# A change to a kernel

A Trainium2 kernel in raw Bass. Each change is traced through the code before it is run; then its result is given, and at the end why.

## The inputs

From the reference program:

~~~python
kernel_name = 'mk_gnn_preln_d4_gnn_r32_75fcd3'
~~~

The reference program's inputs, by name, type and shape:

~~~text
x: float32 [3125, 128]
src: int32 [100000]
dst: int32 [100000]
edge_type_16: int32 [100000]
edge_weight: float32 [100000]
L0_gnn_beta: float32 [1]
L0_gnn_eps: float32 [1]
L1_gnn_W1: float32 [128, 128]
L1_gnn_att_src1: float32 [4, 32]
L1_gnn_att_dst1: float32 [4, 32]
L1_gnn_b1: float32 [128]
L1_gnn_W2: float32 [128, 128]
L1_gnn_att_src2: float32 [4, 32]
L1_gnn_att_dst2: float32 [4, 32]
L1_gnn_b2: float32 [128]
L2_gnn_W: float32 [3, 128, 128]
L2_gnn_b: float32 [3, 128]
L2_gnn_gamma: float32 [3, 128]
L2_gnn_beta: float32 [3, 128]
L3_gnn_rel_weights: float32 [16, 128, 128]
L3_gnn_w_lin: float32 [128, 128]
L3_gnn_b_lin: float32 [128]
~~~

## The kernel

This version passes the check below. Parts that the changes do not touch are left out, as marked.

~~~python
from contextlib import ExitStack, contextmanager
import concourse.bass as bass
from concourse import mybir
FP32 = mybir.dt.float32
I32 = mybir.dt.int32
BF16 = mybir.dt.bfloat16
ALU = mybir.AluOpType
ACT = mybir.ActivationFunctionType
AX = mybir.AxisListType
P = 128
N_NODES, D = 3125, 128
N_EDGES = 100000
NT = -(-N_NODES // P)
NPAD = NT * P
LAST_ROWS = N_NODES - (NT - 1) * P
NC_ = -(-N_EDGES // P)
FULL_CHUNKS = N_EDGES // P
TAIL = N_EDGES - FULL_CHUNKS * P
CB = -(-NC_ // P)
NPAIRS = NC_ + NT - 1
G = 4
R = 4
U = R * G
B = 8
BITS = 12
BIT = 2.0 ** 50
ITERS = -(-NPAIRS // U)
NPP = CB * P
NPAIRS_PAD = ITERS * U
# ... lines 30 to 36 left out
NCELLS = NT * NT
NCH = -(-(NC_ + NCELLS) // P) * P
# ... lines 39 to 41 left out
NOWHERE = 1 << 20
WIDE = 5
SEGS = NT // WIDE
# ... lines 45 to 48 left out
    def __init__(self, eng, sem, base=0):
        self.eng, self.sem, self.n, self.base = eng, sem, 0, base
# ... lines 51 to 63 left out
        def sb(name, shape, dt=FP32):
            return ctx.enter_context(nc.sbuf_tensor(f"{name}_{nc.next_id()}", shape, dt))
        def ps(name, shape, dt=FP32):
            return ctx.enter_context(nc.psum_tensor(f"{name}_{nc.next_id()}", shape, dt))
        def sem(name, for_pool_dma=False):
            s = nc.alloc_semaphore(f"{name}_{nc.next_id()}")
            if not for_pool_dma:
                sems.append(s)
            return s
# ... lines 73 to 77 left out
def at(i, n=1):
    return bass.ds(i, n)
def setup(nc, a, m):
    with phase(nc) as (sb, ps, sem, block_):
        raw = [sb(f"raw{k}", [P, CB, P], I32) for k in range(3)]
        w_raw = sb("w_raw", [P, CB, P])
        rec = sb("rec", [P, CB, 4, P])
        ev = sb("ev", [P, CB, P])
        bit, bits = sb("bit", [P, CB, P], I32), sb("bits", [P, BITS, CB, P], BF16)
        values = sb("values", [P, 3, CB, P], BF16)
        rec_pair = sb("rec_pair", [P, CB, 4 * P])
        ends = sb("ends", [1, NC_ - 1], I32)
        end_tile = sb("end_tile", [1, NC_ - 1], I32)
# ... lines 91 to 94 left out
        chunk_i = sb("chunk_i", [P, CB], I32)
# ... lines 96 to 98 left out
        tile_i = sb("tile_i", [P, CB], I32)
        scratch = m.h[:, :, :].rearrange("p t f -> p (t f)")
        tile_all_i = sb("tile_all_i", [P, NPP], I32)
        tile_first = scratch[0:1, NPP:2 * NPP]
        keys_all, below = scratch[:, 2 * NPP:2 * NPP + NC_ - 1], sb("below", [P, NC_ - 1])
        tile_row = sb("tile_row", [1, NPP], I32)
        hi_i = sb("hi_i", [P, NPP], I32)
# ... lines 106 to 110 left out
        word, near, own = sb("word", [1, 1 + NPP // G]), sb("near", [1, NPP // G]), sb("own", [1, NPP // G])
        lo_i, lo_b, lo_ready = sb("lo_i", [P, CB, P], I32), sb("lo_b", [P, CB, P], BF16), sem("lo_ready")
# ... lines 113 to 118 left out
        def _(pool):
            kw = dict(allow_small_or_imprecise_dtypes=True)
            nc.gpsimd.iota(m.iota[:, :], [[1, P]], 0, 0, **kw).then_inc(made, 1)
            nc.gpsimd.iota(m.pcol[:, :], [[0, 1]], 0, 1, **kw).then_inc(made, 1)
            nc.gpsimd.iota(jcol[:, :], [[P, CB]], 0, 1, **kw).then_inc(made, 1)
            nc.gpsimd.iota(chunk_no[:, :], [[1, NC_ - 1]], 0, 0, **kw).then_inc(made, 1)
# ... lines 125 to 130 left out
            for b in range(CB):
                pool.indirect_dma_start(rec_pair[:, b, :], None, m.rec_dram[:, :],
                                        bass.IndirectOffsetOnAxis(ap=chunk_i[:, b:b + 1], axis=0)).then_inc(recs_in, 16)
        @block.sync
        def _(sp):
# ... lines 136 to 148 left out
            sp.dma_start(m.rec_dram.rearrange("(b c) k -> c b k", c=P), rec[:, :, :, :].rearrange("p b k e -> p b (k e)")).then_inc(stored, 16)
# ... lines 150 to 155 left out
            for dram, tile, n in ((m.bits_dram, bits, BITS), (m.values_dram, values, 3)):
                for k in range(n):
                    sp.dma_start(dram[k, :].rearrange("(b c e) -> c b e", c=P, e=P), tile[:, k, :, :]).then_inc(stored, 16)
# ... lines 159 to 162 left out
        def _(dve):
# ... lines 164 to 171 left out
            v.tensor_scalar(m.ident[:, :], m.iota[:, :], m.pcol[:, 0:1], None, ALU.is_equal)
# ... lines 173 to 179 left out
            step(v.tensor_copy(rec[:, :, 0, :], raw[0][:, :, :]))
            step(v.tensor_copy(rec[:, :, 1, :], raw[1][:, :, :]))
            step(v.tensor_copy(rec[:, :, 2, :], w_raw[:, :, :]))
            step(v.tensor_copy(rec[:, :, 3, :], raw[2][:, :, :]))
            step(v.tensor_scalar(ev[:, :, :], w_raw[:, :, :], m.beta[:, 0:1], None, ALU.mult))
            v.scalar_tensor_tensor(rec[:, :, 3, :], rec[:, :, 3, :], float(NPAD), rec[:, :, 0, :], ALU.mult, ALU.add).then_inc(rec_ready, 1)
# ... lines 186 to 189 left out
            step(v.tensor_tensor(tile_f[:, :], jcol[:, :], chunk_f[:, :], ALU.subtract))
            step(v.tensor_scalar(tile_128[:, :], tile_f[:, :], float(P), None, ALU.mult))
            step(v.tensor_scalar(tile_cap[:, :], tile_f[:, :], float(NT - 1), None, ALU.min))
# ... lines 193 to 200 left out
            for k in range(1, G):
                step(v.tensor_tensor(own[:, :], tile_first[:, k::G], tile_first[:, 0::G], ALU.subtract))
# ... lines 203 to 205 left out
            step(v.tensor_scalar(own[:, :], tile_first[:, 0::G], float(D), None, ALU.mult))
# ... lines 207 to 213 left out
            for b in range(CB):
                last = v.tensor_scalar(rec_pair[:, b, P:2 * P], rec_pair[:, b, P:2 * P], tile_128[:, b:b + 1], None, ALU.subtract)
# ... lines 216 to 235 left out
            step(v.scalar_tensor_tensor(m.lo_col[:, :], m.hi_col[:, :], -float(P), m.src_col[:, :], ALU.mult, ALU.add))
        @block.tensor
        def _(pe):
            pe.wait_ge(local, 1)
            pe.wait_ge(rec_ready, 1)
            for b in range(CB):
# ... lines 242 to 248 left out
                nc.tensor.transpose(psum[:, 1, 0, :], rec[:, b, 0, :], m.ident[:, :])
                nc.tensor.transpose(psum[:, 1, 1, :], ev[:, b, :], m.ident[:, :]).then_inc(turned, 1)
def source_softmax(nc, m):
    blocks = -(-NC_ // B)
    blocks += blocks % 2
    assert blocks * B <= NPP
    W2 = 2 * NT
    with phase(nc) as (sb, ps, sem, block_):
# ... lines 257 to 261 left out
        same = sb("same", [P, 2, B, P], BF16)
        mx, below, ex, mates, per_mate, share = (sb(n, [P, 2, B]) for n in ("mx", "below", "ex", "mates", "per_mate", "share"))
        hi1 = sb("hi1", [P, 2, B, NT])
        moved = sb("moved", [P, 2, B, 3 * NT])
# ... lines 266 to 280 left out
        hi_pair_i, hi_pair = sb("hi_pair_i", [P, NPAIRS_PAD], I32), sb("hi_pair", [P, NPAIRS_PAD])
        of_tile, chosen = sb("of_tile", [P, 2, B, NT]), sb("chosen", [P, 2, B, 3, NT])
        top_pair = sb("top_pair", [P, NPAIRS_PAD])
        row_in = [sem("row_in0"), sem("row_in1")]
        high, laid_out, told, chose, picked, lowered, shared_out = (sem(n) for n in ("high", "laid_out", "told", "chose", "picked", "lowered", "shared_out"))
        rounds = NPAIRS_PAD // B
# ... lines 287 to 290 left out
        def _(pool):
            sort_edges(nc, m, pool, moved_on)
            pool.wait_ge(table_out, 16)
            for j in range(EARLY * LOAD):
                pool.indirect_dma_start(early_row(m, j), None, m.l0_dram[:, :],
                                        bass.IndirectOffsetOnAxis(ap=m.src_pair[:, j:j + 1], axis=0)).then_inc(ahead, 16)
# ... lines 297 to 322 left out
        def _(dve):
# ... lines 324 to 331 left out
            def place(n, b):
                v.tensor_tensor(onehot[:, b, :, :], mid(m.iota[:, :], B), bc(m.lo_col[:, at(n * B, B)], P), ALU.is_equal)
            def begin(n, b):
                cols = at(n * B, B)
                v.tensor_tensor(hi1[:, b, :, :], mid(m.iota[:, 0:NT], B), bc(m.hi_col[:, cols], NT), ALU.is_equal)
# ... lines 337 to 339 left out
                v.tensor_tensor(below[:, b, :], m.ev_col[:, cols], mx[:, b, :], ALU.subtract).then_inc(gap1, 1)
            def complete(n, b):
                dve.wait_ge(exp1, n + 1)
                v.reciprocal(per_mate[:, b, :], mates[:, b, :]).then_inc(shared, 1)
                v.tensor_copy(moved[:, b, :, W2:], hi1[:, b, :, :])
                dve.wait_ge(shared, n * 2 + 1)
                v.tensor_tensor(share[:, b, :], mx[:, b, :], per_mate[:, b, :], ALU.mult).then_inc(shared, 1)
                v.tensor_tensor(moved[:, b, :, 0:NT], hi1[:, b, :, :], bc(ex[:, b, :], NT), ALU.mult)
                dve.wait_ge(shared, n * 2 + 2)
                v.tensor_tensor(moved[:, b, :, NT:W2], hi1[:, b, :, :], bc(share[:, b, :], NT), ALU.mult).then_inc(ready, 1)
            place(0, 0)
            begin(0, 0)
            complete(0, 0)
            place(1, 1)
            begin(1, 1)
            for blk in range(blocks):
# ... lines 356 to 367 left out
                v.tensor_tensor(gap[:, 0:B, :], chunk_max[:, :, :], mid(new_max[:, :], B), ALU.subtract)
                v.tensor_tensor(gap[:, B, :], m.seg_max[:, :], new_max[:, :], ALU.subtract).then_inc(gap2, 1)
                if blk + 2 < blocks:
                    place(blk + 2, b)
# ... lines 372 to 383 left out
            step(v.tensor_scalar(hi_pair_i[:, :], m.src_pair[:, 0:NPAIRS_PAD], 7, None, ALU.arith_shift_right))
# ... lines 385 to 395 left out
            for n in range(rounds):
# ... lines 397 to 399 left out
                v.tensor_scalar(turned[:, n % 2, :], lo_row[n % 2][:, :], m.pcol[:, 0:1], None, ALU.is_equal).then_inc(laid_out, 1)
                if n:
                    choose(n - 1)
                v.tensor_tensor(of_tile[:, n % 2, :, :], mid(m.iota[:, 0:NT], B), bc(hi_pair[:, n * B:(n + 1) * B], NT), ALU.is_equal).then_inc(high, 1)
# ... lines 404 to 408 left out
            v.tensor_tensor(top_pair[:, :], m.ev_pair[:, 0:NPAIRS_PAD], top_pair[:, :], ALU.subtract).then_inc(lowered, 1)
# ... lines 410 to 428 left out
        def _(pe):
# ... lines 430 to 438 left out
                last.then_inc(laid, 1)
            def move(n, b):
                pe.wait_ge(ready, n + 1)
                for u in range(B):
                    last = nc.tensor.matmul(psum[:, b, u, 0:3 * NT], onehot[:, b, u, :], moved[:, b, u, :], start=True, stop=True)
                last.then_inc(summed, 1)
            pe.wait_ge(made, 1)
            lay(0, 48)
            lay(1, 48)
            for n in range(blocks):
                pe.wait_ge(exp1, n + 1)
                if n + 2 < blocks:
                    lay(n % 2, 48 * ((n + 2) // 2 + 1))
                move(n, n % 2)
            for n in range(rounds):
                pe.wait_ge(laid_out, n + 1)
                if n >= 2:
                    pe.wait_ge(chose, n - 1)
                for u in range(B):
                    last = nc.tensor.matmul(psum[:, n % 2, u, 0:3 * NT], turned[:, n % 2, u * P:(u + 1) * P],
                                            max_parts[:, :, :].rearrange("p k t -> p (k t)"), start=True, stop=True)
                last.then_inc(told, 1)
HEAD = 64
def cells(nc, m):
    KB = NCH // P
    with phase(nc) as (sb, ps, sem, block_):
        tile_all_i, tile_all = sb("tile_all_i", [P, NPP], I32), sb("tile_all", [P, NPP])
        tile_col_i, tile_col = sb("tile_col_i", [P, CB], I32), sb("tile_col", [P, CB])
        later, later_b = sb("later", [P, P]), sb("later_b", [P, P], BF16)
        ones, ones_b = sb("ones", [P, P]), sb("ones_b", [P, 1], BF16)
        of_tile = sb("of_tile", [P, CB, NT], BF16)
        tile_of = sb("tile_of", [P, NPP])
        before = sb("before", [P, CB * (CB + 1) // 2, P], BF16)
        hi_i, hi, inside, lo = sb("hi_i", [P, NPP], I32), sb("hi", [P, NPP]), sb("inside", [P, NPP]), sb("lo", [P, NPP])
        strip = sb("strip", [P, NPP, NT], BF16)
        counts = sb("counts", [P, CB, NT], BF16)
        size, size_i, chunks, upto, base, turned = (sb("size", [NT, NT]), sb("size_i", [NT, NT], I32), sb("chunks", [NT, NT]),
                                                    sb("upto", [NT, NT]), sb("base", [NT, NT]), sb("turned", [NT, NT]))
        end, end_i = sb("end", [NT, SEGS]), sb("end_i", [NT, SEGS], I32)
        spread_base = sb("spread_base", [NT, NT, NT])
        first = sb("first", [P, CB, NT])
# ... lines 480 to 486 stand in the diff
        number = sb("number", [P, KB], I32)
        row_tile, quarter, within = (sb(n, [P, KB]) for n in ("row_tile", "quarter", "within"))
        codes, code_row = sb("codes", [P, 2, KB]), sb("code_row", [1, NCH])
        need = sb("need", [1, NCH // G])
        word = sb("word", [1, NCH // G])
        total, var, sq = sb("total", [P, NT]), sb("var", [P, NT]), sb("sq", [P, 2, D])
        centred, measured, bent = sem("centred"), sem("measured"), sem("bent")
        placed, var_ready, root, n2, root2, scattered = sem("placed"), sem("var_ready"), sem("root"), sem("n2"), sem("root2"), sem("scattered", True)
        empty = sb("empty", [P, NCH * 3 // 4])[:, :]
        psum = ps("rank", [P, 8, 512])
        tiles_in, numbered, split, totalled, counted, sized, summed, based, spread, offs, taken, ranked, select, d_ = (
            sem(n) for n in ("tiles_in", "numbered", "split", "totalled", "counted", "sized", "summed", "based", "spread", "offs",
                             "taken", "ranked", "select", "d"))
        first_ready, first_out, cell_ready, cell_out, cells_in, blank, blanked, flipped, ends_ready, ends_out, ends_in = (
            sem(n) for n in ("first_ready", "first_out", "cell_ready", "cell_out", "cells_in", "blank", "blanked", "flipped",
                             "ends_ready", "ends_out", "ends_in"))
        row_in = [sem("row_in0"), sem("row_in1")]
        block = block_()
        groups = [range(j, min(j + SELECT, P * b + P)) for b in range(CB) for j in range(P * b, P * b + P, SELECT)]
        per_block = -(-P // SELECT)
# ... lines 507 to 518 stand in the diff
            with nc.allow_non_contiguous_dma(reason="one number a pair"):
                sp.dma_start(tile_col_i[:, :], m.tile_dram.rearrange("(b p) -> p b", p=P)).then_inc(tiles_in, 16)
# ... lines 521 to 527 stand in the diff
            for b in range(2):
                sp.dma_start(row[b % 2], m.first_dram[b * P:(b + 1) * P, :].rearrange("(o p) t -> o (p t)", o=1)).then_inc(row_in[b % 2], 16)
            sp.wait_ge(cell_ready, 1)
            with nc.allow_non_contiguous_dma(reason="one number a chunk"):
                for k in range(2):
                    sp.dma_start(m.cell_dram[k].rearrange("(b p) -> p b", p=P), codes[:, k, :]).then_inc(cell_out, 16)
            sp.wait_ge(cell_out, 32)
            sp.dma_start(code_row[:, :], m.cell_dram[0].rearrange("(o n) -> o n", o=1)).then_inc(cells_in, 16)
            with nc.allow_non_contiguous_dma(reason="one number of four"):
                sp.dma_start(need[:, :], m.cell_dram[1].rearrange("(o n g) -> o n g", o=1, g=G)[:, :, G - 1]).then_inc(cells_in, 16)
            for b in range(2, CB):
                sp.wait_ge(ranked, per_block * (b - 1))
                sp.dma_start(row[b % 2], m.first_dram[b * P:(b + 1) * P, :].rearrange("(o p) t -> o (p t)", o=1)).then_inc(row_in[b % 2], 16)
            sp.wait_ge(ends_ready, 1)
            with nc.allow_non_contiguous_dma(reason="one number a tile"):
                sp.dma_start(m.ends_dram.rearrange("(p g) -> p g", g=SEGS), end_i[:, :]).then_inc(ends_out, 16)
            sp.wait_ge(ends_out, 16)
            sp.dma_start(m.ends_row[:, :], m.ends_dram.rearrange("(o t) -> o t", o=1)).then_inc(ends_in, 16)
            sp.wait_ge(blanked, 64)
            sp.wait_ge(ends_in, 16)
        @block.vector
        def _(dve):
            v = nc.vector
            step = Chain(dve, d_)
            step(v.memset(ones[:, :], 1.0))
            step(v.memset(ones_b[:, :], 1.0))
            step(v.tensor_scalar(later[:, :], m.iota[:, :], m.pcol[:, 0:1], None, ALU.is_gt))
            step(v.tensor_copy(later_b[:, :], later[:, :]))
            step(v.tensor_scalar(hi_i[:, :], m.src_pair[:, :], 7, None, ALU.arith_shift_right))
            step(v.tensor_copy(hi[:, :], hi_i[:, :]))
            step(v.tensor_copy(lo[:, :], m.src_pair[:, :]))
            step(v.scalar_tensor_tensor(m.rec[:, :, 0], hi[:, 0:NPAIRS_PAD], -float(P), lo[:, 0:NPAIRS_PAD], ALU.mult, ALU.add))
            step(v.tensor_copy(m.rec[:, :, 1], m.loc_pair[:, 0:NPAIRS_PAD]))
            step(v.tensor_copy(m.rec[:, :, 2], m.w_pair[:, 0:NPAIRS_PAD]))
            step(v.tensor_scalar(inside[:, :], m.loc_pair[:, :], 0.0, None, ALU.is_ge))
            step(v.scalar_tensor_tensor(inside[:, :], m.loc_pair[:, :], float(P), inside[:, :], ALU.is_lt, ALU.mult))
            step(v.scalar_tensor_tensor(hi[:, :], hi[:, :], 1.0, inside[:, :], ALU.add, ALU.mult))
            step(v.tensor_scalar(hi[:, :], hi[:, :], -1.0, None, ALU.add))
            v.tensor_tensor(strip[:, :, :], mid(m.iota[:, 0:NT], NPP), bc(hi[:, :], NT), ALU.is_equal).then_inc(split, 1)
            dve.wait_ge(tiles_in, 32)
            step(v.tensor_copy(tile_col[:, :], tile_col_i[:, :]))
            step(v.tensor_copy(tile_all[:, :], tile_all_i[:, :]))
            for b in range(CB):
                step(v.tensor_scalar(of_tile[:, b, :], m.iota[:, 0:NT], tile_col[:, b:b + 1], None, ALU.is_equal))
            step(v.tensor_scalar(tile_of[:, :], tile_all[:, :], m.pcol[:, 0:1], None, ALU.is_equal))
            for b in range(CB):
                cols = slice(b * P, (b + 1) * P)
                for c in range(b):
                    step(v.tensor_scalar(before[:, b * (b + 1) // 2 + c, :], tile_all[:, cols], tile_col[:, c:c + 1], None, ALU.is_equal))
                step(v.scalar_tensor_tensor(before[:, b * (b + 1) // 2 + b, :], tile_all[:, cols], tile_col[:, b:b + 1], later[:, :], ALU.is_equal, ALU.mult))
            dve.wait_ge(totalled, 1)
            v.tensor_copy(counts[:, :, :], psum[:, 0, 0:CB * NT].rearrange("p (b t) -> p b t", t=NT)).then_inc(counted, 1)
            dve.wait_ge(sized, 1)
            step(v.tensor_scalar(size[:, :], psum[0:NT, 1, 0:NT], float(P - 1), None, ALU.add))
            step(v.tensor_copy(size_i[:, :], size[:, :]))
            step(v.tensor_scalar(size_i[:, :], size_i[:, :], 7, None, ALU.arith_shift_right))
            step(v.tensor_copy(chunks[:, :], size_i[:, :]))
            step(v.tensor_scalar(chunks[:, :], chunks[:, :], 1.0, None, ALU.max))
            v.tensor_tensor_scan(upto[:, :], ones[0:NT, 0:NT], chunks[:, :], 0.0, ALU.mult, ALU.add).then_inc(summed, 1)
            dve.wait_ge(summed, 2)
            step(v.tensor_tensor(base[:, :], upto[:, :], chunks[:, :], ALU.subtract))
            step(v.tensor_tensor(base[:, :], base[:, :], psum[0:NT, 2, 0:1].to_broadcast([NT, NT]), ALU.add))
            step(v.tensor_copy(end[:, 0:SEGS - 1], base[:, WIDE::WIDE]))
            step(v.tensor_tensor(end[:, SEGS - 1:], base[:, NT - 1:NT], chunks[:, NT - 1:NT], ALU.add))
            v.tensor_copy(end_i[:, :], end[:, :]).then_inc(ends_ready, 1)
            v.tensor_tensor(spread_base[:, :, :], bc(m.ident[0:NT, 0:NT], NT), mid(base[:, :], NT), ALU.mult).then_inc(based, 1)
            dve.wait_ge(flipped, 1)
            v.tensor_scalar(turned[:, :], psum[0:NT, 2, NT:2 * NT], float(P), None, ALU.mult).then_inc(based, 1)
            dve.wait_ge(offs, 1)
            v.tensor_copy(first[:, :, :], psum[:, 3, 0:CB * NT].rearrange("p (b t) -> p b t", t=NT)).then_inc(first_ready, 1)
            dve.wait_ge(numbered, 1)
            dve.wait_ge(spread, 1)
            pieces = psum[:, 4:6, :].rearrange("p b n -> p (b n)")[:, 0:NCELLS]
            for b in range(KB):
                step(v.tensor_scalar(below, pieces, kcol[:, b:b + 1], None, ALU.is_le, ALU.add, accum_out=cell[:, b:b + 1]))
            step(v.tensor_scalar(cell[:, :], cell[:, :], -1.0, None, ALU.add))
            step(v.tensor_copy(number[:, :], cell[:, :]))
            step(v.tensor_scalar(number[:, :], number[:, :], 41, None, ALU.mult))
            step(v.tensor_scalar(number[:, :], number[:, :], 10, None, ALU.arith_shift_right))
            step(v.tensor_copy(row_tile[:, :], number[:, :]))
            step(v.scalar_tensor_tensor(within[:, :], row_tile[:, :], -float(NT), cell[:, :], ALU.mult, ALU.add))
            step(v.tensor_copy(number[:, :], within[:, :]))
            step(v.tensor_scalar(number[:, :], number[:, :], 205, None, ALU.mult))
            step(v.tensor_scalar(number[:, :], number[:, :], 10, None, ALU.arith_shift_right))
            step(v.tensor_copy(quarter[:, :], number[:, :]))
            step(v.scalar_tensor_tensor(within[:, :], quarter[:, :], -float(WIDE), within[:, :], ALU.mult, ALU.add))
            step(v.scalar_tensor_tensor(quarter[:, :], row_tile[:, :], float(SEGS), quarter[:, :], ALU.mult, ALU.add))
            step(v.tensor_scalar(codes[:, 1, :], quarter[:, :], 1.0, None, ALU.add))
            step(v.tensor_copy(number[:, :], quarter[:, :]))
# ... lines 617 to 622 stand in the diff
                step(v.tensor_copy(slot[:, cols], slot_i[:, cols]))
                step(v.tensor_scalar(slot_i[:, cols], slot_i[:, cols], 7, None, ALU.arith_shift_right))
# ... lines 625 to 633 stand in the diff
                dve.wait_ge(ranked, g + 1)
                v.tensor_tensor(prod[:, g % 2, 0:n * NT], psum[:, 6 + g % 2, 0:n * NT],
                                strip[:, cols, :].rearrange("p j t -> p (j t)"), ALU.mult).then_inc(taken, 1)
                dve.wait_ge(taken, g + 1)
                v.tensor_reduce(slot[:, cols], prod[:, g % 2, 0:n * NT].rearrange("p (j t) -> p j t", t=NT), AX.X, ALU.add).then_inc(select, 1)
                if g % per_block == per_block - 1:
                    dve.wait_ge(select, g + 1)
                    settle(g // per_block)
                if g == 3:
                    step(v.tensor_reduce(total[:, :], m.x[:, :, :], AX.X, ALU.add))
                    step(v.tensor_scalar(total[:, :], total[:, :], 1.0 / D, None, ALU.mult))
                if g == 9:
                    v.tensor_tensor(m.h[:, :, :], m.x[:, :, :], bc(total[:, :], D), ALU.subtract).then_inc(centred, 1)
                if g == 18:
                    dve.wait_ge(measured, NT)
                    v.tensor_scalar(var[:, :], var[:, :], 1.0 / D, EPS, ALU.mult, ALU.add).then_inc(var_ready, 1)
                if g == 20:
                    dve.wait_ge(root, 1)
                    step(v.reciprocal(var[:, :], var[:, :]))
                    step(v.tensor_tensor(m.h[:, :, :], m.h[:, :, :], bc(var[:, :], D), ALU.mult))
                if g == 23:
                    v.tensor_scalar(m.h[:, :, :], m.h[:, :, :], 0.0, None, ALU.max).then_inc(bent, 1)
                if g == 32:
                    dve.wait_ge(measured, 2 * NT)
                    v.tensor_scalar(m.norm[:, :], m.norm[:, :], 1e-24, None, ALU.max).then_inc(n2, 1)
                if g == 36:
                    dve.wait_ge(cells_in, 32)
                    step(v.memset(word[:, :], 0.0))
                if 36 <= g < 36 + G:
                    c = g - 36
                    step(v.scalar_tensor_tensor(word[:, :], code_row[:, c::G], float(SPOTS) ** c, word[:, :], ALU.mult, ALU.add))
                if g == 43:
                    step(v.scalar_tensor_tensor(word[:, :], need[:, :], float(SPOTS) ** G, word[:, :], ALU.mult, ALU.add))
                    step(v.tensor_copy(m.spot_row[:, :], word[:, :]))
            dve.wait_ge(root2, 1)
        @block.scalar
        def _(act):
            act.wait_ge(centred, 1)
            for t in range(NT):
                if t >= 2:
                    act.wait_ge(measured, t - 1)
# ... lines 675 to 680 left out
                nc.scalar.activation(sq[:, (NT + t) % 2, :], m.h[:, t, :], ACT.Square, accum_out=m.norm[:, t:t + 1]).then_inc(measured, 1)
            act.wait_ge(n2, 1)
            nc.scalar.activation(m.norm[:, :], m.norm[:, :], ACT.Sqrt).then_inc(root2, 1)
        @block.tensor
        def _(pe):
            pe.wait_ge(split, 1)
            for b in range(CB):
                for t in range(NT):
                    last = nc.tensor.matmul(psum[:, 0, b * NT + t:b * NT + t + 1], strip[:, b * P:(b + 1) * P, t], ones_b[:, :], start=True, stop=True)
            last.then_inc(totalled, 1)
            pe.wait_ge(counted, 1)
            for b in range(CB):
                last = nc.tensor.matmul(psum[0:NT, 1, 0:NT], counts[:, b, :], of_tile[:, b, :], start=b == 0, stop=b == CB - 1)
            last.then_inc(sized, 1)
            pe.wait_ge(summed, 1)
            nc.tensor.matmul(psum[0:NT, 2, 0:1], later[0:NT, 0:NT], upto[:, NT - 1:NT], start=True, stop=True).then_inc(summed, 1)
            pe.wait_ge(based, 1)
            nc.tensor.transpose(psum[0:NT, 2, NT:2 * NT], base[:, :], m.ident[0:NT, 0:NT]).then_inc(flipped, 1)
            pe.wait_ge(based, 2)
            for b in range(CB):
                out = psum[:, 3, b * NT:(b + 1) * NT]
                for c in range(b + 1):
                    nc.tensor.matmul(out, before[:, b * (b + 1) // 2 + c, :], counts[:, c, :], start=c == 0, stop=False)
                last = nc.tensor.matmul(out, tile_of[0:NT, b * P:(b + 1) * P], turned[:, :], start=False, stop=True)
            last.then_inc(offs, 1)
            flat = spread_base[:, :, :].rearrange("p a b -> p (a b)")
            nc.tensor.matmul(psum[:, 4, :], ones[0:NT, :], flat[:, 0:512], start=True, stop=True)
            nc.tensor.matmul(psum[:, 5, 0:NCELLS - 512], ones[0:NT, :], flat[:, 512:], start=True, stop=True).then_inc(spread, 1)
            for g, js in enumerate(groups):
                b, n = g // per_block, len(js)
                if g >= 2:
                    pe.wait_ge(taken, g - 1)
                out = psum[:, 6 + g % 2, 0:n * NT]
                nc.tensor.matmul(out, later_b[:, :], strip[:, js[0]:js[-1] + 1, :].rearrange("p j t -> p (j t)"), start=True, stop=False)
                pe.wait_ge(row_in[b % 2], 16 * (b // 2 + 1))
                at0 = (js[0] - b * P) * NT
                last = nc.tensor.matmul(out, ones[0:1, :], row[b % 2][:, at0:at0 + n * NT], start=False, stop=True).then_inc(ranked, 1)
def sort_edges(nc, m, pool, moved):
    done = HEAD // G
    for gi in range(done, ITERS * R):
        g = gi % R
# ... lines 722 to 729 stand in the diff
LOADS = 8
GROUPS = NPAIRS_PAD // G
TURNS = NCH // BB
STAGES = 4
LATER = 16
GROUP_AT = [LATER + g * (TURNS - LATER) // GROUPS for g in range(GROUPS)]
def early_row(m, j):
    return m.acc[:, :, :].rearrange("p t f -> p (t f)")[:, j * D:(j + 1) * D]
def dense_and_l0(nc, m):
    LAST = NT * SEGS
    groups_of = [[g for g in range(GROUPS) if GROUP_AT[g] == n] for n in range(TURNS)]
    with phase(nc) as (sb, ps, sem, block_):
        rec = sb("rec", [P, NCH, 3])
        from_, to = sb("from", [P, 2, BB, P]), sb("to", [P, 2, BB, 2, P])
        stage = sb("stage", [P, STAGES, 2, WIDE, P])
        clean, zeros_b = sb("clean", [P, 2 * WIDE, 2, P]), sb("zeros_b", [P, 512], BF16)
        total = ps("total", [P, 8 * 512])
        spots = total[:, :].rearrange("p (s n) -> p s n", n=2 * P)
        onehot = sb("onehot", [P, U, P])
        acc = m.acc2[:, :, :].rearrange("p t f -> p (t f)")
        ring = [m.acc[:, :, :].rearrange("p t f -> p (t f)")[:, k * LOAD * D:(k + 1) * LOAD * D].rearrange("p (u f) -> p u f", f=D) for k in range(EARLY)]
        ring += [sb(f"ring{k}", [P, LOAD, D])[:, :, :] for k in range(LOADS - EARLY)]
        rec_in, cleared, from_hot, hot, to_hot, summed, evicted, freed = (
            sem(n) for n in ("rec_in", "cleared", "from_hot", "hot", "to_hot", "summed", "evicted", "freed"))
        stored = [sem(f"stored{k}") for k in range(STAGES)]
        fetched = [sem(f"fetched{k}", True) for k in range(LOADS)]
        placed, gathered, added = (sem(n) for n in ("placed", "gathered", "added"))
        block = block_()
        def fetched_row(j):
            return ring[j // LOAD % LOADS][:, j % LOAD, :]
        def window(g):
            return total[:, (6 + g % 2) * 512:(7 + g % 2) * 512]
        def clean_for(q):
            own = q // SEGS - q % SEGS * WIDE
            first = WIDE - 1 - own if 0 <= own < WIDE else WIDE
            return clean[:, first:first + WIDE, :, :].rearrange("p o k d -> p (o k d)")
        @block.gpsimd
        def _(pool):
            for q in range(EARLY, NPAIRS_PAD // LOAD):
                if q >= LOADS:
                    pool.wait_ge(gathered, (q - LOADS + 1) * PER_LOAD)
                for j in range(q * LOAD, q * LOAD + LOAD):
                    pool.indirect_dma_start(fetched_row(j), None, m.l0_dram[:, :],
# ... lines 773 to 779 stand in the diff
                sp.dma_start(m.ac_dram[t][:, :, g * WIDE * P:(g + 1) * WIDE * P],
                             stage[:, q % STAGES, :, :, :].rearrange("p k o d -> p k (o d)")).then_inc(stored[q % STAGES], 16)
            for k in range(STAGES):
                sp.wait_ge(stored[k], 16 * ((LAST + STAGES - 1 - k) // STAGES))
        @block.scalar
        def _(act):
            act.wait_ge(cleared, 4)
            for q in range(LAST):
                full = spots[:, q % BUFS * ROOM:q % BUFS * ROOM + WIDE, :]
                if q < LAST - 1:
                    end = act.value_load(m.ends_row[0:1, q:q + 1], min_val=1, max_val=NCH)
                    act.wait_ge(summed, end)
                    act.nop(nofuse=True)
                else:
                    act.wait_ge(summed, NCH)
                if q >= STAGES:
                    act.wait_ge(stored[q % STAGES], 16 * (q // STAGES))
                nc.scalar.activation(stage[:, q % STAGES, :, :, :].rearrange("p k o d -> p o k d"),
                                     full.rearrange("p o (k d) -> p o k d", k=2), ACT.Copy).then_inc(evicted, 1)
                act.wait_ge(evicted, q + 1)
                nc.scalar.activation(full.rearrange("p o n -> p (o n)"), clean_for(q + BUFS), ACT.Copy).then_inc(freed, 1)
        @block.vector
        def _(dve):
            v = nc.vector
            def mark(k, hots=()):
                b, cols = k // 2 % 2, slice(k * G, (k + 1) * G)
                half = slice(k % 2 * G, (k % 2 + 1) * G)
                v.tensor_tensor(to[:, b, half, 1, :], mid(m.iota[:, :], G), bc(rec[:, cols, 1], P), ALU.is_equal).then_inc(hot, 1)
                place(hots[0:1])
                v.tensor_tensor(from_[:, b, half, :], mid(m.iota[:, :], G), bc(rec[:, cols, 0], P), ALU.is_equal).then_inc(from_hot, 1)
                place(hots[1:2])
                dve.wait_ge(hot, k + 1)
                v.tensor_tensor(to[:, b, half, 0, :], to[:, b, half, 1, :], bc(rec[:, cols, 2], P), ALU.mult).then_inc(to_hot, 1)
                place(hots[2:])
            def place(js):
                for j in js:
                    g = j // G
                    if g >= R and j % G == 0:
                        dve.wait_ge(gathered, g - R + 1)
                    last = v.tensor_scalar(onehot[:, j % U, :], m.iota[:, :], m.loc_pair[:, j:j + 1], m.share_pair[:, j:j + 1], ALU.is_equal, ALU.mult)
                    if j % G == G - 1:
                        last.then_inc(placed, 1)
# ... lines 822 to 837 left out
            dve.wait_ge(rec_in, 16)
            for k in range(4):
                mark(k)
            for n in range(TURNS):
# ... lines 842 to 850 left out
                else:
                    place(hots)
# ... lines 853 to 904 left out
def layernorm_relu(nc, m, out):
    with phase(nc) as (sb, ps, sem, block_):
# ... lines 907 to 911 left out
        def _(dve):
# ... lines 913 to 916 left out
            step(v.tensor_tensor(out[:, :, 0:D], m.x[:, :, :], bc(total[:, :], D), ALU.subtract))
# ... lines 918 to 933 left out
def relation_sum(nc, m):
    groups = [range(j, min(j + G, NPAIRS)) for j in range(0, NPAIRS, G)]
    with phase(nc) as (sb, ps, sem, block_):
        ring = sb("ring", [P, SLOTS, D])
# ... lines 938 to 944 left out
        def _(pool):
            for q, js in enumerate(groups):
                if q >= AHEAD:
                    pool.wait_ge(summed, q - AHEAD + 1)
                for j in js:
                    pool.indirect_dma_start(ring[:, j % SLOTS, :], None, m.rel_dram[:, :],
                                            bass.IndirectOffsetOnAxis(ap=m.rel_pair[:, j:j + 1], axis=0)).then_inc(fetched[q % AHEAD], 16)
        @block.vector
        def _(dve):
            v = nc.vector
            v.memset(zeros[:, :], 0.0).then_inc(cleared, 1)
            for gi, js in enumerate(groups):
                if gi >= R:
                    dve.wait_ge(summed, gi - R + 1)
                for j in js:
                    last = v.tensor_scalar(onehot[:, j % U, :], m.iota[:, :], m.loc_pair[:, j:j + 1], None, ALU.is_equal)
# ... lines 961 to 983 left out
def split3(dve, step, v, x, parts, rest, back):
    step(v.tensor_copy(rest, x))
    for k, part in enumerate(parts):
        step(v.tensor_copy(part, rest))
        step(v.tensor_copy(back, part))
        if k < 2:
            step(v.tensor_tensor(rest, rest, back, ALU.subtract))
# ... lines 991 to 1049 left out
def gat_layer(nc, m, weight, att_src, att_dst, bias, first):
    blocks = [slice(k * 512, min(k * 512 + 512, NPAD)) for k in range(7)]
    acc, acc2, h = (r.rearrange("p t f -> p (t f)") for r in (m.acc[:, :, :], m.acc2[:, :, :], m.h[:, :, :]))
    with phase(nc) as (sb0, ps0, sem0, block0):
# ... lines 1054 to 1058 left out
        with phase(nc) as (sb, ps, sem, block_):
# ... lines 1060 to 1073 left out
            def _(dve):
                v = nc.vector
                step = Chain(dve, d_)
                for k in range(HEADS):
                    step(v.tensor_scalar(low[:, k:k + 1], m.pcol[:, :], float(k * HC), None, ALU.is_ge))
                    step(v.tensor_scalar(high[:, k:k + 1], m.pcol[:, :], float((k + 1) * HC), None, ALU.is_lt))
# ... lines 1080 to 1454 left out
def dinv_along(nc, m):
    with phase(nc) as (sb, ps, sem, block_):
# ... lines 1457 to 1462 left out
        def _(dve):
# ... lines 1464 to 1470 left out
            step(v.tensor_tensor(safe[:, :], safe[:, :], pos[:, :], ALU.subtract))
# ... lines 1472 to 1491 left out
def gcn_layer(nc, m, l, weight, b, gamma, beta):
    with phase(nc) as (sb, ps, sem, block_):
# ... lines 1494 to 1538 left out
        def _(dve):
# ... lines 1540 to 1555 left out
            step(v.tensor_scalar(hT, lastT, mv[:, 0:1], scale[:, 0:1], ALU.subtract, ALU.mult))
# ... lines 1557 to 1595 left out
        b_in, d_, ready, tanhed, final, out = (sem(n) for n in ("b_in", "d", "ready", "tanhed", "final", "out"))
        block = block_()
        @block.sync
        def _(sp):
            sp.dma_start(b_row[:, :], row_of(b_lin)).then_inc(b_in, 16)
            sp.wait_ge(final, 1)
            sp.dma_start(out_dram[0:(NT - 1) * P, :].rearrange("(t p) f -> p t f", p=P), m.x[:, 0:NT - 1, :]).then_inc(out, 16)
            sp.dma_start(out_dram[(NT - 1) * P:, :], m.x[0:LAST_ROWS, NT - 1, :]).then_inc(out, 16)
            sp.wait_ge(out, 32)
        @block.vector
        def _(dve):
            v = nc.vector
            step = Chain(dve, d_)
            step(v.tensor_tensor(m.acc[:, :, 0:D], m.acc[:, :, 0:D], bc(m.cnt_inv[:, :], D), ALU.mult))
            step(v.tensor_tensor(m.acc[:, :, 0:D], m.acc[:, :, 0:D], m.acc2[:, :, 0:D], ALU.add))
            dve.wait_ge(b_in, 16)
            v.tensor_tensor(m.acc[:, :, 0:D], m.acc[:, :, 0:D], mid(b_row[:, :], NT), ALU.add).then_inc(ready, 1)
            dve.wait_ge(tanhed, 1)
            v.tensor_tensor(m.x[:, :, :], m.x[:, :, :], m.acc[:, :, 0:D], ALU.add).then_inc(final, 1)
        @block.scalar
        def _(act):
            act.wait_ge(ready, 1)
            nc.scalar.activation(m.acc[:, :, 0:D], m.acc[:, :, 0:D], ACT.Tanh).then_inc(tanhed, 1)
class Memory:
    pass
def gnn_kernel(nc, a, out_dram, stop=99):
    m = Memory()
    with ExitStack() as ctx:
        def sb(name, shape, dt=FP32):
            return ctx.enter_context(nc.sbuf_tensor(name, shape, dt))
        m.iota, m.ident = sb("iota", [P, P]), sb("ident", [P, P])
        m.pcol = sb("pcol", [P, 1])
        m.beta, m.eps1 = sb("beta", [P, 1]), sb("eps1", [P, 1])
        m.x, m.h = sb("x", [P, NT, D]), sb("h", [P, NT, D])
        m.acc, m.acc2 = sb("acc", [P, NT, D]), sb("acc2", [P, NT, GROW3])
        m.dinv, m.cnt_inv, m.deg, m.cnt = (sb(n, [P, NT]) for n in ("dinv", "cnt_inv", "deg", "cnt"))
        m.rel_pair, m.loc_pair = sb("rel_pair", [P, NPP], I32), sb("loc_pair", [P, NPP])
        m.word_row = sb("word_row", [1, 1 + NPP // G], I32)
        def dram(name, shape, dt=FP32):
            return nc.dram_tensor(name, shape, dt, kind="Internal").ap()
        m.rec_dram = dram("rec_dram", [NPP, 4 * P])
        m.bits_dram, m.values_dram = dram("bits_dram", [BITS, NPP * P], BF16), dram("values_dram", [3, NPP * P], BF16)
# ... lines 1638 to 1644 stand in the diff
        with ExitStack() as tables:
            m.spot_row, m.ends_row = (tables.enter_context(nc.sbuf_tensor(n, [1, k], I32)) for n, k in (
                ("spot_row", NCH // G), ("ends_row", NT * SEGS)))
            m.near_row, m.base_row = (tables.enter_context(nc.sbuf_tensor(n, [1, k], I32)) for n, k in (
                ("near_row", NPP // G // 2), ("base_row", NPP // G)))
            m.src_pair = tables.enter_context(nc.sbuf_tensor("src_pair", [P, NPP], I32))
            m.share_pair = tables.enter_context(nc.sbuf_tensor("share_pair", [P, NPAIRS_PAD], FP32))
            with ExitStack() as early:
                def sb0(name, shape, dt=FP32):
                    return early.enter_context(nc.sbuf_tensor(name, shape, dt))
                m.src_col, m.ev_col, m.hi_col, m.lo_col = (sb0(n, [P, NPP]) for n in ("src_col", "ev_col", "hi_col", "lo_col"))
                m.ev_pair, m.w_pair = sb0("ev_pair", [P, NPP]), sb0("w_pair", [P, NPP])
                m.seg_max, m.seg_sum, m.norm = sb0("seg_max", [P, NT]), sb0("seg_sum", [P, NT]), sb0("norm", [P, NT])
                setup(nc, a, m)
                m.rec, m.place = sb0("rec", [P, NPAIRS_PAD, 3]), sb0("place", [P, NPAIRS_PAD], I32)
                cells(nc, m)
                source_softmax(nc, m)
            dense_and_l0(nc, m)
            l0_finish(nc, m)
        m.hT = sb("hT", [P, NPAD])
        if stop > 1:
            with ExitStack() as middle:
                def sb1(name, shape):
                    return middle.enter_context(nc.sbuf_tensor(name, shape, FP32))
                layernorm_relu(nc, m, m.h)
                flip_nodes(nc, m, m.h, m.hT)
                gat_layer(nc, m, a["L1_gnn_W1"], a["L1_gnn_att_src1"], a["L1_gnn_att_dst1"], a["L1_gnn_b1"], True)
                gat_layer(nc, m, a["L1_gnn_W2"], a["L1_gnn_att_src2"], a["L1_gnn_att_dst2"], a["L1_gnn_b2"], False)
                flip_nodes(nc, m, m.hT[:, :].rearrange("p (t n) -> p t n", t=NT), m.h[:, :, :].rearrange("p t f -> p (t f)"))
                add_to_x(nc, m, m.h[:, :, :])
        if stop > 2:
            with ExitStack() as late:
                m.lastT = late.enter_context(nc.sbuf_tensor("lastT", [P, NPAD], FP32))
                m.dinv_row = late.enter_context(nc.sbuf_tensor("dinv_row", [P, NPAD], FP32))
                dinv_along(nc, m)
                layernorm_relu(nc, m, m.h)
                flip_nodes(nc, m, m.h, m.hT)
                for l in range(3):
                    gcn_layer(nc, m, l, a["L2_gnn_W"][l], a["L2_gnn_b"][l], a["L2_gnn_gamma"][l], a["L2_gnn_beta"][l])
                flip_nodes(nc, m, m.hT[:, :].rearrange("p (t n) -> p t n", t=NT), m.h[:, :, :].rearrange("p t f -> p (t f)"))
                add_to_x(nc, m, m.h[:, :, :])
# ... lines 1686 to 1709 left out
~~~

## The check

Each version is built for the chip and then run in the instruction-level simulator with its race detector on. The run must end, and the outputs must be finite and agree with the reference within bounds. A version can fail by a data race, a semaphore race, a deadlock, NaN or inf, wrong values, a read of memory that it has not written, or a refusal by the build. The simulator fills memory that was never written with NaN and refuses most reads of bytes that still belong to an earlier tile.

## Change 1, to the kernel above

~~~diff
--- before.py
+++ after.py
@@ -480,7 +480,8 @@
         row = [r.rearrange("p t f -> p (t f)")[0:1, 0:P * NT] for r in (m.acc[:, :, :], m.acc2[:, :, :])]
         prod = sb("prod", [P, 2, SELECT * NT])
         slot, slot_i, chunk_of = tile_all, hi_i, lo
-        kcol = sb("kcol", [P, KB])
+        kcol, spare = sb("kcol", [P, KB]), sb("spare", [P, NPP])
+        spared = sem("spared")
         cell = sb("cell", [P, KB])
         scratch = m.h[:, :, :].rearrange("p t f -> p (t f)")
         below = scratch[:, 0:NCELLS]
@@ -507,12 +508,12 @@
         @block.gpsimd
         def _(pool):
             nc.gpsimd.iota(kcol[:, :], [[P, KB]], 0, 1, allow_small_or_imprecise_dtypes=True).then_inc(numbered, 1)
+            nc.gpsimd.iota(spare[:, :], [[P, NPP]], P * NCH, 1, allow_small_or_imprecise_dtypes=True).then_inc(spared, 1)
             nc.gpsimd.memset(empty, 1000.0).then_inc(blank, 1)
             pool.wait_ge(blanked, 64)
             pool.wait_ge(placed, 1)
             for j in range(HEAD):
-                pool.indirect_dma_start(m.cells_dram[:, :], bass.IndirectOffsetOnAxis(ap=m.place[:, j:j + 1], axis=0), m.rec[:, j, :], None,
-                                        bounds_check=P * NCH - 1, oob_is_err=False).then_inc(scattered, 16)
+                pool.indirect_dma_start(m.cells_dram[:, :], bass.IndirectOffsetOnAxis(ap=m.place[:, j:j + 1], axis=0), m.rec[:, j, :], None).then_inc(scattered, 16)
             pool.wait_ge(scattered, 16 * HEAD)
         @block.sync
         def _(sp):
@@ -521,7 +522,7 @@
             sp.dma_start(tile_all_i[:, :], m.tile_dram.rearrange("(o j) -> o j", o=1).to_broadcast([P, NPP])).then_inc(tiles_in, 16)
             sp.wait_ge(blank, 1)
             for k in range(4):
-                sp.dma_start(m.cells_dram.rearrange("(q p k) c -> q p (k c)", q=4, p=P)[k], empty).then_inc(blanked, 16)
+                sp.dma_start(m.cells_dram[0:P * NCH, :].rearrange("(q p k) c -> q p (k c)", q=4, p=P)[k], empty).then_inc(blanked, 16)
             sp.wait_ge(first_ready, 1)
             sp.dma_start(m.first_dram.rearrange("(b p) t -> p b t", p=P), first[:, :, :]).then_inc(first_out, 16)
             sp.wait_ge(first_out, 16)
@@ -617,6 +618,7 @@
             step(v.tensor_scalar(number[:, :], number[:, :], BUFS - 1, None, ALU.bitwise_and))
             step(v.tensor_copy(quarter[:, :], number[:, :]))
             v.scalar_tensor_tensor(codes[:, 0, :], quarter[:, :], float(ROOM), within[:, :], ALU.mult, ALU.add).then_inc(cell_ready, 1)
+            dve.wait_ge(spared, 1)
             def settle(b):
                 cols, last = slice(b * P, (b + 1) * P), min((b + 1) * P, NPAIRS_PAD)
                 step(v.tensor_copy(slot_i[:, cols], slot[:, cols]))
@@ -625,9 +627,9 @@
                 step(v.tensor_copy(chunk_of[:, cols], slot_i[:, cols]))
                 step(v.scalar_tensor_tensor(slot[:, cols], chunk_of[:, cols], -float(P), slot[:, cols], ALU.mult, ALU.add))
                 step(v.scalar_tensor_tensor(slot[:, cols], slot[:, cols], float(NCH), chunk_of[:, cols], ALU.mult, ALU.add))
-                step(v.tensor_scalar(slot[:, cols], slot[:, cols], -float(NOWHERE), None, ALU.add))
+                step(v.tensor_tensor(slot[:, cols], slot[:, cols], spare[:, cols], ALU.subtract))
                 step(v.tensor_tensor(slot[:, cols], slot[:, cols], inside[:, cols], ALU.mult))
-                step(v.tensor_scalar(slot[:, cols], slot[:, cols], float(NOWHERE), None, ALU.add))
+                step(v.tensor_tensor(slot[:, cols], slot[:, cols], spare[:, cols], ALU.add))
                 v.tensor_copy(m.place[:, b * P:last], slot[:, b * P:last]).then_inc(placed, 1)
             for g, js in enumerate(groups):
                 cols, n = slice(js[0], js[-1] + 1), len(js)
@@ -722,8 +724,7 @@
         if gi >= done + R:
             pool.wait_ge(moved[g], 16 * G * ((gi - done) // R))
         for j in range(gi * G, gi * G + G):
-            pool.indirect_dma_start(m.cells_dram[:, :], bass.IndirectOffsetOnAxis(ap=m.place[:, j:j + 1], axis=0), m.rec[:, j, :], None,
-                                    bounds_check=P * NCH - 1, oob_is_err=False).then_inc(moved[g], 16)
+            pool.indirect_dma_start(m.cells_dram[:, :], bass.IndirectOffsetOnAxis(ap=m.place[:, j:j + 1], axis=0), m.rec[:, j, :], None).then_inc(moved[g], 16)
 LOAD = 12
 EARLY = 2
 PER_LOAD = LOAD // G
@@ -773,7 +774,7 @@
                                             bass.IndirectOffsetOnAxis(ap=m.src_pair[:, j:j + 1], axis=0)).then_inc(fetched[q % LOADS], 16)
         @block.sync
         def _(sp):
-            sp.dma_start(rec[:, :, :], m.cells_dram.rearrange("(p k) c -> p k c", p=P)).then_inc(rec_in, 16)
+            sp.dma_start(rec[:, :, :], m.cells_dram[0:P * NCH, :].rearrange("(p k) c -> p k c", p=P)).then_inc(rec_in, 16)
             for q in range(LAST):
                 t, g = q // SEGS, q % SEGS
                 sp.wait_ge(evicted, q + 1)
@@ -1638,7 +1639,7 @@
         m.l0_dram, m.lo_dram = dram("l0_dram", [NPAD, D]), dram("lo_dram", [NPP * P], BF16)
         m.rel_dram = dram("rel_dram", [N_RELS * NPAD, D])
         m.first_dram, m.cell_dram = dram("first_dram", [NPP, NT]), dram("cell_dram", [2, NCH])
-        m.cells_dram, m.ends_dram = dram("cells_dram", [P * NCH, 3]), dram("ends_dram", [NT * SEGS], I32)
+        m.cells_dram, m.ends_dram = dram("cells_dram", [P * NCH + P * NPAIRS_PAD, 3]), dram("ends_dram", [NT * SEGS], I32)
         m.ac_dram = dram("ac_dram", [NT, P, 2, NPAD])
         m.mask_dram = dram("mask_dram", [NT, P, NPAD], BF16)
         m.tile_dram = dram("tile_dram", [NPP], I32)
~~~

### Trace

1. The hunks, in order.
- Hunk 1: new SBUF tensor `spare` [P, NPP] fp32 and new semaphore `spared` in `cells`.
- Hunk 2: a Pool iota writes `spare` and raises `spared`; the HEAD scatters lose `bounds_check` and `oob_is_err=False`.
- Hunk 3: the four blanking DMAs are limited to rows `0:P * NCH` of `cells_dram`.
- Hunk 4: `dve.wait_ge(spared, 1)` stands before `settle`.
- Hunk 5: `settle` uses `spare[:, cols]` in place of the constant NOWHERE, two `tensor_tensor` operations.
- Hunk 6: the scatters of `sort_edges` lose the bounds check.
- Hunk 7: the load of `rec` in `dense_and_l0` reads only rows `0:P * NCH`.
- Hunk 8: `cells_dram` grows by `P * NPAIRS_PAD` rows.

2. Constants. NT = 25. NC_ = ceil(100000/128) = 782. CB = 7, NPP = 896. NPAIRS = 782 + 24 = 806, U = 16, ITERS = 51, NPAIRS_PAD = 816. NCELLS = 625, NCH = ceil(1407/128)·128 = 1408, KB = 11. P·NCH = 180224. New row count: 180224 + 128·816 = 180224 + 104448 = 284672.

3. Values of `spare`. The form is fixed by `iota(kcol, [[P, KB]], 0, 1)`: pattern step P along the free axis, a base, and multiplier 1 per partition. So spare[p, j] = 180224 + 128·j + p. spare[0,0] = 180224; spare[5,400] = 231429; spare[127,815] = 180224 + 104320 + 127 = 284671; spare[127,895] = 294911. All are below 2^24 and exact in fp32. Does the largest leave the tensor? `last = min((b + 1) * P, NPAIRS_PAD)` and `v.tensor_copy(m.place[:, b * P:last], slot[:, b * P:last])` stop at column 815 for b = 6 (768 to 816), so 284671 is the top index that reaches `m.place`, the last valid row.

4. Arithmetic in `settle`. After the two `scalar_tensor_tensor` lines, slot = (slot mod 128)·NCH + chunk. Then (slot − spare)·inside + spare. With inside = 1 the result is slot, exact since both magnitudes are under 2^19. With inside = 0: `hi` is −1 there, `strip` is all zero over t, `prod` is a finite PSUM value times zero, slot is 0, and the result is spare. Could a valid edge, formerly dropped by the bounds check, now run past row 180223? The largest is 127·1408 + chunk, with chunk below the total of `chunks`. Each cell has max(1, ceil(size/128)) chunks, so the total is at most 625 + 781 = 1406 with 100000 edges, under 1408. If the 96 padded edges of the tail chunk count as inside, 100096/128 = 782 gives 1407, still under. The index stays at or below 180223.

5. Which columns are scattered? HEAD covers j = 0..63. `sort_edges` runs gi from 16 to ITERS·R − 1 = 203, so j = 64..815. Every one lies within `m.place` [P, 816].

6. Repeated destinations. The Trainium skill, page "DMA: Bandwidth & Descriptors", warns that scatter indices must be unique within one DMA and that nothing orders DMAs across engines. For the spare rows 128·j + p is one-to-one in (p, j): DMA j owns rows 180224 + 128j to 180224 + 128j + 127, disjoint from every other DMA and from the valid range. Valid slots are computed as before. No two DMAs in flight name the same row. The destination pattern `m.cells_dram[:, :]` nominally covers the whole tensor for every scatter; that was so before, and the true rows are disjoint.

7. Order of `spare`. Writer: the Pool iota with `.then_inc(spared, 1)` on the instruction itself. Readers: the two `tensor_tensor` lines in `settle`, first reached at the end of block 0 in the group loop, after `dve.wait_ge(spared, 1)` in the Vector stream. One increment, one wait for 1, so no other increment can meet it. Can the wait hang? The iota is the second Pool instruction with no wait in front of it, so it always completes. Its Pool neighbours write `kcol` and `empty`, other tensors, and neither reads `spare`; the warning about consecutive Pool instructions concerns reading another core's output and has no case here.

8. Legality of the new Vector operations. Output and first input `slot[:, cols]` (alias of `tile_all`, fp32), second input `spare[:, cols]`, fp32, [128,128], all SBUF, all starting at partition 0, so the two inputs share a quadrant. Both are wrapped in `step(...)`, as the replaced lines were, which keeps the read-after-write chain on `slot`. The count of `step` calls is unchanged.

9. Blanking against scatters. `m.cells_dram[0:P * NCH, :]` as (q=4, p=128, k): k = 180224/512 = 352, (k c) = 1056 = NCH·3/4, the width of `empty`. Four DMAs give `blanked` = 64, and `pool.wait_ge(blanked, 64)` precedes the first scatter. `pool.wait_ge(placed, 1)` covers columns 0..127, which include the HEAD columns.

10. Unwritten DRAM. Rows from 180224 up are never blanked, and rows of valid (p, j) stay unwritten. Who reads them? The only printed reader is the `rec` load, now `[0:P * NCH, :]` as p=128, k=1408, matching `rec` [P, 1408, 3]. The scatters are plain copies with no accumulate, so they do not read their destination. The spare rows are write-only.

11. Scatter sources. `m.rec[:, j, :]` for outside edges is now really read and stored. All three fields are written for all partitions and columns 0..815 by the three `step` lines on `m.rec[:, :, 0..2]`, ahead of `placed` in the Vector chain. They come from `src_pair`, `loc_pair` and `w_pair`, whose writers in `setup` are left out; these values were already copied into `m.rec` before the change, and none of them in the spare rows flows to an output.

12. Completion counts. Each scatter still adds 16: `scattered` reaches 1024 = 16·HEAD, and the `moved[g]` waits keep their values. The final wait on `moved_on` before `dense_and_l0` is in lines left out and untouched.

13. Space. `spare` adds 896·4 = 3584 bytes per partition. Printed tensors live in `cells`: outer x, h, acc 38400; iota, ident 1024; rel, loc 7168; small rows about 5500; src, share 6848; six [P,NPP] 21504; rec, place 13056; roughly 93800. Inside: tile_all pair 7168, tile_of 3584, before 7168, hi, hi_i, inside, lo 14336, strip 44800, spread_base 2500, code_row 5632, need and word 2816, empty 4224, sq 1024, others about 3500, spare 3584; roughly 100300. The sum is 194100 plus `acc2` (at least 12800, since a row of P·NT floats is taken from it) and `prod`: at least 206900 against about 212992. GROW3 and SELECT are left out, so the total cannot be closed. With `prod` near 4000 bytes (SELECT·NT ≤ 512) and acc2 near 13100 it comes to about 211200, a margin under 2 KiB on rounded terms. One more semaphore is a small demand.

14. Weighing. No ordering, index or value fault follows from the printed lines. The riskiest new access is the scatter to row 284671, closed by `last = min((b + 1) * P, NPAIRS_PAD)` with the new size `P * NCH + P * NPAIRS_PAD`; the read of `spare` is closed by `dve.wait_ge(spared, 1)`. The open risk is the thin SBUF margin, a possible refusal that the printed lines do not establish. The forecast is a pass.

Verdict before the run: it passes the check (chance of passing: 72 in 100).

### Result

The version passed the check.

## Why change 1 passed

A near version failed with a data race:

~~~text
RaceCondition: Single-core race (core 0)
WRITE(cells_dram) without proper synchronization with prior op WRITE(cells_dram) that updates moved_on3_2060 to 2928, but this WRITE only waited on moved_on3_2060 >= 2880. Both are SDMA packets (numbered per (queue, engine) ring, over the whole run, in the order their producers registered them): prior is packet #805 on SWDGE queue 0 (qPoolDynamic) engine 0; current is packet #812 on SWDGE queue 0 (qPoolDynamic) engine 0: same ring (engine 0), but no packet from #805 up to (not including) #812 carries DMB or WB, and a bit on the later packet itself orders nothing before it. Remedy: DMB or WB on [cut]
[cut]
~~~

From that version to this one (the hunks that bear on the fault; one other is left out):

~~~diff
--- before.py
+++ after.py
@@ -481,5 +481,6 @@
         prod = sb("prod", [P, 2, SELECT * NT])
         slot, slot_i, chunk_of = tile_all, hi_i, lo
-        kcol, spare = sb("kcol", [P, KB]), sb("spare", [P, 1])
+        kcol, spare = sb("kcol", [P, KB]), sb("spare", [P, NPP])
+        spared = sem("spared")
         cell = sb("cell", [P, KB])
         scratch = m.h[:, :, :].rearrange("p t f -> p (t f)")
@@ -508,4 +509,5 @@
         def _(pool):
             nc.gpsimd.iota(kcol[:, :], [[P, KB]], 0, 1, allow_small_or_imprecise_dtypes=True).then_inc(numbered, 1)
+            nc.gpsimd.iota(spare[:, :], [[P, NPP]], P * NCH, 1, allow_small_or_imprecise_dtypes=True).then_inc(spared, 1)
             nc.gpsimd.memset(empty, 1000.0).then_inc(blank, 1)
             pool.wait_ge(blanked, 64)
@@ -559,5 +561,4 @@
             step(v.tensor_copy(m.rec[:, :, 1], m.loc_pair[:, 0:NPAIRS_PAD]))
             step(v.tensor_copy(m.rec[:, :, 2], m.w_pair[:, 0:NPAIRS_PAD]))
-            step(v.tensor_scalar(spare[:, :], m.pcol[:, :], float(P * NCH), None, ALU.add))
             step(v.tensor_scalar(inside[:, :], m.loc_pair[:, :], 0.0, None, ALU.is_ge))
             step(v.scalar_tensor_tensor(inside[:, :], m.loc_pair[:, :], float(P), inside[:, :], ALU.is_lt, ALU.mult))
@@ -626,7 +628,7 @@
                 step(v.scalar_tensor_tensor(slot[:, cols], chunk_of[:, cols], -float(P), slot[:, cols], ALU.mult, ALU.add))
                 step(v.scalar_tensor_tensor(slot[:, cols], slot[:, cols], float(NCH), chunk_of[:, cols], ALU.mult, ALU.add))
-                step(v.tensor_scalar(slot[:, cols], slot[:, cols], spare[:, 0:1], None, ALU.subtract))
+                step(v.tensor_tensor(slot[:, cols], slot[:, cols], spare[:, cols], ALU.subtract))
                 step(v.tensor_tensor(slot[:, cols], slot[:, cols], inside[:, cols], ALU.mult))
-                step(v.tensor_scalar(slot[:, cols], slot[:, cols], spare[:, 0:1], None, ALU.add))
+                step(v.tensor_tensor(slot[:, cols], slot[:, cols], spare[:, cols], ALU.add))
                 v.tensor_copy(m.place[:, b * P:last], slot[:, b * P:last]).then_inc(placed, 1)
             for g, js in enumerate(groups):
@@ -1638,5 +1640,5 @@
         m.rel_dram = dram("rel_dram", [N_RELS * NPAD, D])
         m.first_dram, m.cell_dram = dram("first_dram", [NPP, NT]), dram("cell_dram", [2, NCH])
-        m.cells_dram, m.ends_dram = dram("cells_dram", [P * NCH + P, 3]), dram("ends_dram", [NT * SEGS], I32)
+        m.cells_dram, m.ends_dram = dram("cells_dram", [P * NCH + P * NPAIRS_PAD, 3]), dram("ends_dram", [NT * SEGS], I32)
         m.ac_dram = dram("ac_dram", [NT, P, 2, NPAD])
         m.mask_dram = dram("mask_dram", [NT, P, NPAD], BF16)
~~~

Without `bounds_check`, entries with `inside` = 0 are really written, so each needs a row that no other scatter in flight writes. The iota `[[P, NPP]], P * NCH, 1` gives spare[p, j] = 180224 + 128·j + p, so scatter j alone owns 128 spare rows. `last` stops at column 815, whose top row 284671 is the last of `P * NCH + P * NPAIRS_PAD` = 284672.

The near version had `spare` as [P, 1], `m.pcol` plus `P * NCH`, so every scatter sent partition p's outside entry to row 180224 + p. `sort_edges` waits only for the group R places back. The message's 2880 is 64·45, the wait of gi = 199, and 2928 is three increments later. The prior write is likely j = 798 and the current one a later scatter.

The deciding rule is in the message: two writes of the same bytes by packets on one ring, with no DMB or WB between them and no wait that covers the earlier one, are unordered. The Trainium skill, "DMA: Bandwidth & Descriptors", agrees that one queue or engine does not order two DMAs.

The same scatter lines and waits stand in the passing version, where disjoint rows protect them. In the original, the bounds check dropped those entries. No printed line reads the spare rows. A chip run is not run.

The trace in hindsight. The forecast was right. Step 6 decided it, by showing that 128·j + p is one-to-one, the property the near version lacked; steps 3 and 5 fixed the range.

Step 13 is false in "small rows about 5500": the five printed rows come to 900 + 1408 + 500 + 448 + 896 = 4152 bytes, or 4864 with the other small outer tensors. Its listed outer terms add to 93500, not 93800, and its "others about 3500" come to about 3900. Its 211200 total and its margin rested on guesses for the left-out GROW3 and SELECT. Steps 11 and 12 rested on left-out writers and a left-out final wait, and step 6 took the uniqueness of valid slots without tracing it.

The pass settles that SBUF space sufficed and that the whole-tensor destination `m.cells_dram[:, :]` raised no race in the simulator.

To carry over. When a scatter's bounds check is replaced by spare rows for discarded entries, check that the spare index is unique across all scatters in flight together, not only within one DMA, and that the largest index used fits the enlarged tensor.
